# A change to a kernel

A Trainium2 kernel in raw Bass. Each change is traced through the code before it is run; then its result is given, and at the end why.

## The inputs

From the reference program:

~~~python
kernel_name = 'mk_decoder_postln_d1_seqx_r8_ee6d6b'
~~~

The reference program's inputs, by name, type and shape:

~~~text
x: float32 [2, 512, 128]
ctx_1024: float32 [2, 154, 128]
L0_attn_Wq: float32 [128, 128]
L0_attn_Wk: float32 [128, 128]
L0_attn_Wv: float32 [128, 128]
L0_attn_Wf: float32 [128, 16]
L0_attn_Wbet: float32 [128, 16]
L0_attn_Wo: float32 [128, 128]
L0_attn_delta: float32 [16]
L0_attn_lamb_params: float32 [128]
L0_attn_norm_weight: float32 [128]
L0_attn_gate_w1: float32 [128, 8]
L0_attn_gate_w2: float32 [8, 128]
L0_xattn_Wq: float32 [128, 128]
L0_xattn_bq: float32 [128]
L0_xattn_Wk: float32 [128, 128]
L0_xattn_bk: float32 [128]
L0_xattn_Wv: float32 [128, 128]
L0_xattn_bv: float32 [128]
L0_xattn_Wo: float32 [128, 128]
L0_xattn_bo: float32 [128]
L0_ffn_keys: float32 [16, 128]
L0_ffn_w1: float32 [16, 512, 128]
L0_ffn_b1: float32 [16, 512]
L0_ffn_w2: float32 [16, 128, 512]
L0_ffn_b2: float32 [16, 128]
L0_ffn_rw: float32 [16, 128]
L0_ffn_rb: float32 [16]
~~~

## The kernel

This version passes the check below. Parts that the changes do not touch are left out, as marked.

~~~python
from contextlib import ExitStack
import concourse.bass as bass
from concourse import mybir
F32 = mybir.dt.float32
F32R = mybir.dt.float32r
U32 = mybir.dt.uint32
ALU = mybir.AluOpType
ACT = mybir.ActivationFunctionType
AX = mybir.AxisListType
P = 128
B, S, D = 2, 512, 128
H, DH = 16, 8
TB = S // P
G = TB * H
NK = DH // 2 + 1
NR = NK + DH
# ... lines 17 to 19 left out
NQ = H // 4
E, F = 16, 512
FC = F // P
# ... lines 23 to 34 left out
def decoder_layer(nc, xTok, xT, ctxT, wqkv, wsmall, gw2, wo, cols, rowsb, xw, keysrw, b2, w1T, w2T, b1T, consts, gate_rows, out):
    ctx = ExitStack()
    with ctx:
# ... lines 38 to 47 left out
        PS = ctx.enter_context(nc.psum_tensor("PS", [P, 8, 512], F32))
# ... lines 49 to 152 left out
        kE = scratch[:, 4 * S - E:]
        scratch = Osb[:].rearrange("p q s -> p (q s)")
        kxS = scratch[:, 0:NQ * B * C].bitcast(F32R).rearrange("p (q n) -> p q n", q=NQ)
        ctxR = scratch[:, NQ * B * C:NQ * B * C + B * 4 * 32].rearrange("p (b a n) -> p b a n", b=B, a=4)
        names = """ld_x ld_first ld_attn ld_late kv_ready pool_set wrepv_ready w3_ready ctxR_ready lamb_ln lamb_ready
        wrep_ready k_ready q_ready zb_ready zf_ready gh_ready g2_ready ksum_ready ksq_ready kcp_ready ghc_ready beta_ready
        f_ready gate_ready qt_ready qsq_ready qcp_ready kinv_ready qinv_ready kvec_ready qss_ready kd_ready
        rep_ready rep_used rep_sb eliminated zeros_ready kk_ready tr_ready m_ready solved qsT_ready okv_ready oT_ready og_ready
        ogsq_ready ogms_ready ogr_ready attn_ready attny_ready stats_ready rstd_ready last_stats last_rstd x1_ready x1T_ready x1T_sb
        xq_ready qh_ready ql_ready ms_ready mx_ready nmx_ready nm_ready mh_ready qm_ready sc_ready p_ready pv_done
        ox_sb xt_ready on_ready onT_ready onT_sb xy_ready x2_ready x2T_ready x2H_ready x2L_ready lg_ready xsq_ready
        m_zero w4_diff w4_ready g_ready gT_ready gT_sb acc_in_ready acc_init keysq_ready key_ready kE_sb kx_ready kxH_ready kx_sb
        vx_ready vx_sb rc_ready ks_ready v_ready cE_ready kxS_ready ws_ready gslot_ready
        dve_chain act_chain pool_chain factors_ready factors_kept last_pivot last_rows solved_last second_factors second_kept w2s_ready high_ready high_dve low_ready yT_ready gate_product gated ld_gates accT_ready first_stats first_rstd first_rows h_ready gelu_ready y_ready y_sb last_y_ready kept_done acc_done out_done fin_ready"""
        s = {n: sem(n) for n in names.split()}
        ld_w1 = [sem(f"ld_w1_{i}") for i in range(2)]
        ld_w2 = [sem(f"ld_w2_{i}") for i in range(2)]
        ld_b1 = [sem(f"ld_b1_{i}") for i in range(2)]
        wh_ready = [sem(f"wh_ready_{i}") for i in range(2)]
        ld_gb = [sem(f"ld_gb_{i}") for i in range(2)]
        ld_w2s = [sem(f"ld_w2s_{i}") for i in range(E // 2 - 1)]
        block = ctx.enter_context(nc.Block())
        N_X, N_FIRST, N_ATTN, N_LATE = 2, 5, 11, 6
        FRONT = (["k", "q", "ksum", "zb", "zf", ("rep", 0), ("rep", 1), "gh", ("rep", 2), ("rep", 3), ("rep", 4), "g2",
                  "qT", ("rep", 5), ("rep", 6), "qss", ("rep", 7), ("tr", 0), ("tr", 1), ("rep", 8), ("tr", 2),
                  ("rep", 9), ("tr", 3), ("tr", 4), ("rep", 10), ("rep", 11), ("rep", 12)],
                 ["k", "q", "ksum", "zb", "zf", "qT", "gh", "qss", "g2"] + [("rep", n) for n in range(NR)]
                 + [("tr", d) for d in range(NK)])
        KEPT = 4
        FIRST_BANKS = {"k": 4, "q": 6, "ksum": 0, "zb": 1, "zf": 2, "gh": 5, "g2": 5, "qT": 7, "qss": 4}
        def front_bank(b, item):
            if isinstance(item, tuple):
                kind, n = item
                if b:
                    return 1 + n % 3 if kind == "rep" else (6, 7, 2, 3, 1)[n]
                return (3, 0, 1)[n % 3] if kind == "rep" else (7, 4)[n % 2]
            return FRONT[1].index(item) % 2 if b else FIRST_BANKS[item]
        def forget(b):
            return fgt[:] if b else PS[:, FIRST_BANKS["zf"], :]
        def factor_row(k):
            row = PS[:, 2 + k % 2, 0:(DH - k) * GV].rearrange("p (j g) -> p j g", g=GV)
            return row, PS[:, 2 + k % 2, DH * GV:(DH + 1) * GV]
        first_y = PS[:, 4, 0:DH * GV].rearrange("p (i g) -> p i g", g=GV)
        first_upd = PS[:, 5:8, :].rearrange("p b n -> p (b n)")
        def rep_copy(n):
            if n < KEPT + 5:
                return M[:].rearrange("p i j g -> p (i j g)")[:, (n - KEPT) * S:(n - KEPT + 1) * S]
            return (sq, qsq, beta, kinv)[n - KEPT - 5]
# ... lines 201 to 207 stand in the diff
            return PS[:, 4 + k % 2, 0:(DH - k) * G].rearrange("p (j g) -> p j g", g=G)
        second_upd = PS[:, 6:8, :].rearrange("p b n -> p (b n)")
        STATES = [(0, 0)] + [(d, wrapped) for d in range(1, NK - 1) for wrapped in (0, 1)] + [(NK - 1, 0)]
        def state_copy(m):
            d, wrapped = STATES[m]
            i0, i1 = (DH - d, DH) if wrapped else (0, min(DH - d, d if d == NK - 1 else DH))
            first = d if not wrapped else (DH - d)
            entries = M[:].rearrange("p i j g -> p (i j) g")[:, first:first + (i1 - i0 - 1) * (DH + 2) + 1:DH + 2, :]
            return d, entries, i0, i1
        def state_read(b, d):
            return NM * b + max(m for m in range(NM) if STATES[m][0] == d) + 1
        def front_read(item, b):
            if isinstance(item, tuple):
                kind, n = item
                if kind == "rep" and b and n >= KEPT:
                    return "rep_sb", n - KEPT + 1
                return ("rep_used", NR * b + n + 1) if kind == "rep" else ("m_ready", state_read(b, n))
            if item == "zf" and not b:
                return "kv_ready", DH
            return {"q": "qcp_ready", "qT": "qsq_ready", "qss": "qinv_ready", "k": "kcp_ready", "zb": "beta_ready",
                    "zf": "f_ready", "ksum": "kinv_ready", "gh": "ghc_ready", "g2": "gate_ready"}[item], b + 1
        def h_bank(b, n):
            if b == 0:
                return n if n < FC else n % 2
            return (0, 1, 6, 7)[n % 4]
        def y_bank(u):
            return 2 + u % 2
        TAIL = dict(solutions=25, head_outputs=26, head_squares=28, attn_projection=30, x1_rows=31,
                    x1_transposes=33, cross_queries=35, score_maxima=37, maxima=46, scores=48, head_rows=51,
                    norm_transposes=52, cross_projection=53, x2_rows=55, x2_transposes=57, logits=58,
                    weigh=59, gate_transposes=62, bias_rows=63)
        def maxima_tiles(q):
            k = q - TAIL["score_maxima"]
            if k in range(NQ * TB // 2):
                return range(2 * k, 2 * k + 1), range(2 * k + 1, 2 * k + 2)
            return (), ()
        LAST_BANKS = (3, 4, 5, 0)
        KEPT_Y = [Pt[:, 1, :], Pt[:, 2, :], Pt[:, 3, :], xT_sb[:, 0, :], xT_sb[:, 1, :],
                  x_sb[:, 0].rearrange("p t d -> p (t d)"), gateT[:, 0, :], fgt[:], kc[:]]
        NKEPT = len(KEPT_Y)
        TURNED = E - 2
        LAG = 3
        hidH = rounded("hidR", [P, 2, FC, S], "hid")[:, 1]
        hidL = rounded("OsbR", [P, FC, S], "Osb")
        AkkR, AkvR = rounded("AkkR", [P, DH, S], "Akk"), rounded("AkvR", [P, DH, S], "Akv")
        MR, PtR = rounded("MR", [P, DH, S], "M"), rounded("PtR", [P, FC, S], "Pt")
        Mf = M[:].rearrange("p i j g -> p (i j g)")[:, 0:DH * S].rearrange("p (h n) -> p h n", n=S)
        gate_bc = gateT
# ... lines 256 to 267 left out
        def _(sp):
# ... lines 269 to 289 left out
            sp.wait_ge(s["rep_sb"], NK - KEPT)
# ... lines 291 to 295 left out
            sp.wait_ge(s["rep_sb"], NR - KEPT)
# ... lines 297 to 301 left out
            for u in range(8, E):
# ... lines 303 to 306 left out
                elif u == E - 1:
# ... lines 308 to 337 left out
        def _(pe):
# ... lines 339 to 341 left out
            def keep_warm(bank, n):
                for _ in range(n):
                    mm(PS[:, bank, :], ident, xT_sb[:, 0, :], start=True, stop=True)
            def front(b, item):
# ... lines 346 to 351 left out
                elif b:
# ... lines 353 to 360 left out
                elif item == "qT":
                    inc(mm(o, wq, xt, start=True, stop=True), "qt_ready")
                elif item == "qss":
# ... lines 364 to 368 left out
                elif item == "k":
                    inc(mm(o, wqkv_sb[:, 1, :], xt, start=True, stop=True), "k_ready")
                elif item == "zb":
                    inc(mm(o, wfb[:, 1, :], xt, start=True, stop=True), "zb_ready")
                elif item == "zf":
                    inc(mm(o, wfb[:, 0, :], xt, start=True, stop=True), "zf_ready")
                elif item == "ksum":
                    pe.wait_ge(s["ksq_ready"], b + 1)
                    inc(mm(o, headones, sq, start=True, stop=True), "ksum_ready")
                elif item == "gh":
                    inc(mm(o[0:DH, :], gw1, xt, start=True, stop=True), "gh_ready")
                elif item == "g2":
                    pe.wait_ge(s["ghc_ready"], b + 1)
                    inc(mm(o, gw2_sb[:], gateh, start=True, stop=True), "g2_ready")
                elif item[0] == "rep":
# ... lines 384 to 398 left out
                pe.wait_ge(s["solved"], b + 1)
                for t in range(TB):
                    if b == 0 and t == GV // H:
                        pe.wait_ge(s["solved_last"], 1)
                    last = nc.tensor.transpose(PS[:, 4, t * P:(t + 1) * P], xsol[:, t * P:(t + 1) * P], ident)
                inc(last, "qsT_ready")
            def head_outputs(b, ns):
                for n in ns:
                    j = OUT_ORDER[n]
                    pe.wait_ge(s["okv_ready"], DH * b + n + 1)
                    inc(mm(PS[32 * (j // 2):32 * (j // 2) + 32, 5, :], sel[:, j % 2, :], Akv[:, j, :],
                           start=(j % 2 == 0), stop=(j % 2 == 1), tile_position=(0, 32 * (j // 2)),
                           skip_group_check=True), "oT_ready")
            def head_squares(b):
                pe.wait_ge(s["ogsq_ready"], b + 1)
                inc(mm(PS[:, 6, :], headones_j, osq[:], start=True, stop=True), "ogms_ready")
            def attn_projection(b):
                pe.wait_ge(s["attn_ready"], b + 1)
                for t in range(TB):
                    last = mm(PS[:, 7, t * P:(t + 1) * P], attn[:, t * P:(t + 1) * P], wo_sb[:],
                              start=True, stop=True)
                inc(last, "attny_ready")
            def x1_transposes(b):
                for t in range(TB):
                    pe.wait_ge(s["x1_ready"], TB * b + t + 1)
                    last = nc.tensor.transpose(PS[:, 4, t * P:(t + 1) * P], x1[:, t, :], ident)
                inc(last, "x1T_ready")
            def cross_queries(b):
                pe.wait_ge(s["x1T_sb"], b + 1)
                for qd in (1, 2, 3, 0):
                    inc(mm(PS[0:96, 4 + qd, :], w3[:, 0, qd, :, :].rearrange("p r n -> p (r n)"), x1T[:],
                           start=True, stop=True), "xq_ready")
            def score_maxima(b, ns):
                for n in ns:
                    t, qd = divmod(n, NQ)
                    if n < 2:
                        pe.wait_ge(s["ql_ready"], NQ * (b + 1))
                    else:
                        pe.wait_ge(s["mx_ready"], NQ * TB * b + n - 1)
                    for k in range(2):
                        last = mm(PS[:, 4 + 2 * (n % 2) + k, 0:2 * C], QS[0:96, qd, t * P:(t + 1) * P],
                                  KS[0:96, b, qd, 2 * k:2 * k + 2, :].rearrange("p h c -> p (h c)"),
                                  start=True, stop=True)
                    inc(last, "ms_ready")
            def maxima_transposes(b):
                pe.wait_ge(s["nmx_ready"], b + 1)
                for t in range(TB):
                    last = nc.tensor.transpose(PS[:, 4, t * P:(t + 1) * P], nmx[:, t, :], ident)
# ... lines 447 to 458 stand in the diff
            def rest_values(b, qd):
                if qd >= 2:
                    pe.wait_ge(s["ox_sb"], NQ * b + qd - 1)
                pe.wait_ge(s["p_ready"], 20 * b + 5 * qd + 1)
                inc(mm(PS[:, 4 + qd % 2, :], Vr[:, b, qd, :, :].rearrange("p a n -> p (a n)"),
                       prob[5 * qd % 8], start=True, stop=False, skip_group_check=True), "pv_done")
            def head_values(b, qd):
                pe.wait_ge(s["p_ready"], 20 * b + 5 * (qd + 1))
                for a in range(4):
                    inc(mm(PS[32 * a:32 * a + 32, 4 + qd % 2, :], Vm[:, b, 4 * qd + a, :], prob[(5 * qd + 1 + a) % 8],
# ... lines 469 to 476 stand in the diff
                    head_values(b, qd)
            def row_block(b, t, qd):
                return nc.tensor.transpose(PS[:, row_bank(b) + t, qd * P:(qd + 1) * P],
                                           Osb[:, qd, t * P:(t + 1) * P], ident)
            def early_rows(b):
                pe.wait_ge(s["p_ready"], 20 * b + 18)
                pe.wait_ge(s["ox_sb"], NQ * b + NQ - 1)
                for t in range(TB):
                    for qd in range(NQ - 1):
                        row_block(b, t, qd)
            def head_rows(b):
                pe.wait_ge(s["ox_sb"], NQ * (b + 1))
                for t in range(TB):
                    for qd in range(NQ - 1 if b == 0 else 0, NQ):
                        last = row_block(b, t, qd)
                    inc(last, "xt_ready")
            def norm_transposes(b):
                pe.wait_ge(s["on_ready"], b + 1)
                for t in range(TB):
                    last = nc.tensor.transpose(
                        PS[:, 4, t * P:(t + 1) * P],
                        On[:, t * H:(t + 1) * H, :].rearrange("p h k -> p (h k)"), ident)
                inc(last, "onT_ready")
            def cross_projection(b):
                pe.wait_ge(s["onT_sb"], b + 1)
                for t in range(TB):
                    last = mm(PS[:, 5, t * P:(t + 1) * P], OnT[:, t * P:(t + 1) * P], xwo, start=True, stop=True)
                inc(last, "xy_ready")
            def x2_transposes(b):
                for t in range(TB):
                    pe.wait_ge(s["x2_ready"], TB * b + t + 1)
                    last = nc.tensor.transpose(PS[:, 6, t * P:(t + 1) * P], x2[:, b, t, :], ident)
                inc(last, "x2T_ready")
            def logits(b):
                pe.wait_ge(s["rc_ready"], 1)
                pe.wait_ge(s["x2L_ready"], b + 1)
                for t in range(TB):
                    o, blk = PS[:, 7, t * E:(t + 1) * E], slice(t * P, (t + 1) * P)
                    mm(o, x2H[:, b, blk], rcH[:], start=True, stop=False)
                    mm(o, x2H[:, b, blk], rcL[:], start=False, stop=False)
                    last = mm(o, x2L[:, b, blk], rcH[:], start=False, stop=True)
                inc(last, "lg_ready")
            def gate_transposes(b):
                pe.wait_ge(s["g_ready"], b + 1)
                for t in range(TB):
                    last = nc.tensor.transpose(PS[0:E, 4, t * P:(t + 1) * P], gates[:, b * TB + t, :], ident)
                inc(last, "gT_ready")
            def bias_rows(b):
# ... lines 525 to 542 left out
            def context_keys(qds):
                for qd in qds:
                    if qd == 0:
                        pe.wait_ge(s["kE_sb"], 1)
                    elif qd == 1:
# ... lines 548 to 552 left out
            def up_chunk(b, u, c):
# ... lines 554 to 558 left out
                elif b == 1 and n >= 2 * FC:
                    pe.wait_ge(s["low_ready"], n - 2 * FC + 1)
                elif b == 1 and n >= FC:
# ... lines 562 to 566 left out
            def down_block(b, u, t):
                if t == 0:
                    pe.wait_ge(ld_w2[u % 2], 16 * ((E * b + u) // 2 + 1))
                    pe.wait_ge(s["gelu_ready"], FC * (E * b + u + 1))
                    if 2 <= E * b + u < NKEPT + 2:
                        pe.wait_ge(s["y_sb"], u - 1)
                    elif E * b + u >= 2:
                        pe.wait_ge(s["acc_done"], TB * (E * b + u - 1 - NKEPT))
                for c in range(FC):
                    last = mm(PS[:, y_bank(u), t * P:(t + 1) * P],
                              hid[:, u % 2, c, t * P:(t + 1) * P], w2_sb[:, u % 2, c, :],
                              start=(c == 0), stop=(c == FC - 1))
                if t == TB - 1:
                    inc(last, "y_ready")
            def turned_down(m):
                u, c = 1 + m // FC, m % FC
                pe.wait_ge(s["low_ready"], m + 1)
                if c == 0:
                    pe.wait_ge(s["w2s_ready"], u)
                    if u <= 2:
                        pe.wait_ge(s["acc_done"], TB * (E + u - 1 - NKEPT))
# ... lines 588 to 590 left out
                o = PS[:, y_bank(u), :]
# ... lines 592 to 597 left out
                    last = nc.tensor.transpose(PS[:, 2, t * P:(t + 1) * P], accT[:, t * P:(t + 1) * P], ident)
                inc(last, "accT_ready")
            def last_block(t):
                if t == 0:
                    pe.wait_ge(ld_w2[1], 16 * (E // 2 + 1))
                    pe.wait_ge(s["gelu_ready"], 2 * FC * E)
                for c in range(FC):
                    last = mm(PS[:, LAST_BANKS[t], t * P:(t + 1) * P], hid[:, 1, c, t * P:(t + 1) * P],
                              w2_sb[:, 1, c, :], start=(c == 0), stop=(c == FC - 1))
                inc(last, "last_y_ready")
            pe.wait_ge(s["zeros_ready"], 1)
            for _ in range(3):
                mm(PS[:, 7, :], zeros[:, 0:P], zeros, start=True, stop=True)
            pe.wait_ge(s["ld_x"], 16 * N_X)
            for item in FRONT[0][:2]:
                front(0, item)
            pe.wait_ge(s["ld_first"], 16 * (N_FIRST - N_X))
            pe.wait_ge(s["wrep_ready"], 1)
            for item in FRONT[0][2:5]:
                front(0, item)
            pe.wait_ge(s["wrep_ready"], 2 * NK)
            for item in FRONT[0][5:11]:
                front(0, item)
            pe.wait_ge(s["ld_attn"], 16 * (N_ATTN - N_FIRST))
            for item in FRONT[0][11:]:
                front(0, item)
                if item == ("tr", 4):
                    context_values()
                elif item == ("rep", 10):
                    context_keys(range(2))
                elif item == ("rep", 11):
                    context_keys(range(2, NQ))
            for item in FRONT[1][:9]:
                front(1, item)
            pe.wait_ge(s["kx_sb"], NQ)
            front(1, ("rep", 0))
            pe.wait_ge(s["factors_kept"], DH - 1)
            front(1, ("rep", 1))
            pe.wait_ge(s["eliminated"], 1)
            keep_warm(5, 2)
            solutions(0)
            head_outputs(0, range(DH))
            front(1, ("rep", 2))
            head_squares(0)
            front(1, ("rep", 3))
            attn_projection(0)
            front(1, ("rep", 4))
            front(1, ("rep", 5))
            keep_warm(5, 2)
# ... lines 647 to 660 stand in the diff
                scores(0, i)
            for i in range(20):
                if i == 19:
                    early_rows(0)
                cross_step(0, i)
            head_rows(0)
            front(1, ("tr", 0))
            front(1, ("tr", 1))
            norm_transposes(0)
            front(1, ("tr", 2))
            cross_projection(0)
            front(1, ("tr", 3))
            front(1, ("tr", 4))
            keep_warm(0, 2)
            x2_transposes(0)
            pe.wait_ge(s["rep_used"], 2 * NR)
            pe.wait_ge(s["m_ready"], 2 * NM)
            pe.wait_ge(s["ws_ready"], 1)
            pe.wait_ge(s["x2H_ready"], 1)
            for c in range(2):
                mm(PS[:, h_bank(0, c), :], w1H[:, 0, c * P:(c + 1) * P], x2H[:, 0, :], start=True, stop=False)
                mm(PS[:, h_bank(0, c), :], w1L[:, 0, c * P:(c + 1) * P], x2H[:, 0, :], start=False, stop=False)
            pe.wait_ge(s["x2L_ready"], 1)
            for c in range(2):
                inc(mm(PS[:, h_bank(0, c), :], w1H[:, 0, c * P:(c + 1) * P], x2L[:, 0, :], start=False, stop=True), "h_ready")
            logits(0)
            for c in range(2, FC):
                up_chunk(0, 0, c)
            tail = {TAIL["solutions"]: [solutions], TAIL["head_outputs"]: [lambda b: head_outputs(b, range(0, 4))],
                    TAIL["head_outputs"] + 1: [lambda b: head_outputs(b, range(4, DH))],
                    TAIL["head_squares"]: [head_squares], TAIL["attn_projection"]: [attn_projection],
                    TAIL["x1_transposes"]: [x1_transposes], TAIL["cross_queries"]: [cross_queries],
                    TAIL["maxima"]: [maxima_transposes], TAIL["head_rows"]: [head_rows],
                    TAIL["norm_transposes"]: [norm_transposes], TAIL["cross_projection"]: [cross_projection],
                    TAIL["x2_transposes"]: [x2_transposes], TAIL["logits"]: [logits],
                    TAIL["gate_transposes"]: [gate_transposes], TAIL["bias_rows"]: [bias_rows]}
            for q in range(E * FC):
                if q == GATES_0:
                    gate_transposes(0)
                if q == GATES_0 + 1:
# ... lines 701 to 709 stand in the diff
                            down_block(0, u - 1, 1 + i // 10)
                        if i in (3, 13):
                            up_chunk(0, u, i // 10)
                if not 0 <= q - TAIL["scores"] < 2:
                    up_chunk(*divmod(u, E), c)
                score_maxima(1, maxima_tiles(q)[0])
                if q == TAIL["scores"]:
                    down_block(0, u - 1, 3)
                if not 0 <= q - TAIL["scores"] < FC:
                    down_block(0, u - 1, c)
                for part in tail.get(q, ()):
                    part(1)
                score_maxima(1, maxima_tiles(q)[1])
            for m in range(TURNED * FC):
                up_chunk(1, 1 + m // FC, m % FC)
                if m < FC:
                    down_block(1, 0, m)
                if m >= LAG:
                    turned_down(m - LAG)
            for c in range(FC):
                up_chunk(1, E - 1, c)
                if c < LAG:
                    turned_down(TURNED * FC - LAG + c)
            turned_sums()
            for t in range(TB):
                last_block(t)
        @block.scalar
        def _(act):
            A = nc.scalar.activation
            count = {}
            def step(ins, name="act_chain"):
                ins.then_inc(s[name], 1)
                count[name] = count.get(name, 0) + 1
                act.wait_ge(s[name], count[name])
            def copy(dst, src, name):
                step(nc.scalar.copy(dst, src), name)
            def norm_tables(norm):
                nc.scalar.preload_act_table_set(LNEXP)
                norm(1)
            def rsqrt(dst, src, name, scale=1.0, eps=L2_EPS):
                step(A(dst, src, ACT.Ln, bias=epst[:, 0:1] if eps == L2_EPS else epst[:, 1:2], scale=scale))
                step(A(dst, dst, ACT.Exp, scale=-0.5), name)
            def query_norms(b):
                act.wait_ge(s["qss_ready"], b + 1)
                rsqrt(qinv[:, b, :], PS[:, front_bank(b, "qss"), 0:G], "qinv_ready")
            def factors(ks):
                for k in ks:
                    row, _ = factor_row(k)
# ... lines 758 to 760 left out
            def front(b):
                bank = {x: PS[:, front_bank(b, x), :] for x in FRONT[b]}
                act.wait_ge(s["k_ready"], b + 1)
                step(A(sq, bank["k"], ACT.Square), "ksq_ready")
                if b:
                    act.wait_ge(s["kv_ready"], DH * b)
                    nc.scalar.copy(kbeta, bank["k"]).then_inc(s["kcp_ready"], 1)
                act.wait_ge(s["ksum_ready"], b + 1)
                rsqrt(kinv, bank["ksum"], "kinv_ready")
                if b:
                    act.wait_ge(s["q_ready"], b + 1)
                    copy(qtok, bank["q"], "qcp_ready")
                    factors(range(0, 1))
                act.wait_ge(s["zb_ready"], b + 1)
                step(A(beta, bank["zb"], ACT.Sigmoid), "beta_ready")
                act.wait_ge(s["zf_ready"], b + 1)
                step(A(forget(b), bank["zf"], ACT.Sigmoid, bias=delta_col), "f_ready")
                if b:
                    factors(range(1, 2))
                act.wait_ge(s["gh_ready"], b + 1)
                copy(gateh, bank["gh"][0:DH, :], "ghc_ready")
                if b:
                    act.wait_ge(s["qt_ready"], b + 1)
                    step(A(qsq, bank["qT"], ACT.Square), "qsq_ready")
                    factors(range(2, 4))
                act.wait_ge(s["g2_ready"], b + 1)
                step(A(gateT[:, b, :], bank["g2"], ACT.Sigmoid), "gate_ready")
                if not b:
                    act.wait_ge(s["qt_ready"], b + 1)
                    step(A(qsq, bank["qT"], ACT.Square), "qsq_ready")
                else:
                    factors(range(4, 5))
                nc.scalar.preload_act_table_set(LNEXP)
            def right_sides(b):
                dst = M[:, :, DH, :]
                if b == 0:
                    act.wait_ge(s["m_zero"], 1)
                    act.wait_ge(s["q_ready"], 1)
                    copy(dst, PS[:, front_bank(0, "q"), :].rearrange("p (g i) -> p i g", i=DH), "qcp_ready")
                else:
                    act.wait_ge(s["rep_used"], NR + KEPT + 5)
                    copy(dst, qtok.rearrange("p (g i) -> p i g", i=DH), "act_chain")
            def regularised(b):
                act.wait_ge(s["lamb_ready"], 1)
                act.wait_ge(s["kk_ready"], NK * b + 1)
                step(A(Akk[:, 0, :], Akk[:, 0, :], ACT.Identity, bias=lamb[:]), "kd_ready")
            def states(b, ms=range(NM)):
                for m in ms:
                    d, entries, i0, i1 = state_copy(m)
                    act.wait_ge(s["tr_ready"], NK * b + d + 1)
                    copy(entries, PS[:, front_bank(b, ("tr", d)), :].rearrange("p (g i) -> p i g", i=DH)[:, i0:i1, :],
                         "m_ready")
            def head_squares(b):
                act.wait_ge(s["og_ready"], b + 1)
                step(A(osq[:], og[:], ACT.Square), "ogsq_ready")
            def head_norms(b):
                act.wait_ge(s["ogms_ready"], b + 1)
                rsqrt(orr[:], PS[:, 6, :], "ogr_ready", scale=1.0 / DH, eps=NORM_EPS)
            def layer_rstd(n):
                act.wait_ge(s["stats_ready"], n)
                rsqrt(rstd[:], mv[:, :, 1], "rstd_ready", eps=NORM_EPS)
            def x1_columns(b):
                act.wait_ge(s["x1T_ready"], b + 1)
                copy(x1T[:], PS[:, 4, :], "x1T_sb")
            def cross_queries(b):
                for n, qd in enumerate((1, 2, 3, 0)):
                    act.wait_ge(s["xq_ready"], NQ * b + n + 1)
                    step(A(QS[0:96, qd, :], PS[0:96, 4 + qd, :], ACT.Identity, bias=cols_sb[0:96, 3 + qd:4 + qd]),
                         "qh_ready")
            def maxima(b):
                act.wait_ge(s["nm_ready"], b + 1)
                act.wait_ge(s["v_ready"], B)
                copy(mh[96:P, :], PS[96:P, 4, :], "mh_ready")
            def exps(b, i):
                act.wait_ge(s["sc_ready"], 20 * b + i + 1)
                if (b, i) == (1, 1):
                    act.wait_ge(s["kept_done"], 3 * TB)
                if i >= 8:
                    act.wait_ge(s["pv_done"], 20 * b + i - 7)
                step(A(prob[i % 8], PS[:, score_bank(b, i), :], ACT.Exp, scale=SM_SCALE), "p_ready")
            def norm_columns(b):
                act.wait_ge(s["onT_ready"], b + 1)
                copy(OnT[:], PS[:, 4, :], "onT_sb")
            def token_squares(b):
                act.wait_ge(s["x2_ready"], TB * (b + 1))
# ... lines 846 to 855 stand in the diff
                    copy(rep_copy(n), PS[:, front_bank(b, ("rep", n)), :], "rep_sb")
            def x2_columns(b):
                act.wait_ge(s["x2T_ready"], b + 1)
                copy(x2H[:, b, :], PS[:, 6, :], "x2H_ready")
            def top_weights(b):
                act.wait_ge(s["w4_diff"], b + 1)
                step(A(w4[:], w4[:], ACT.Exp), "w4_ready")
            def gate_columns(b):
                act.wait_ge(s["gT_ready"], b + 1)
                copy(gatesT, PS[0:E, 4, :], "gT_sb")
            def gelu_chunk(b, u, c):
                n = FC * u + c
                act.wait_ge(s["h_ready"], FC * E * b + n + 1)
                if c == 0:
                    act.wait_ge(ld_b1[u % 2], 16 * ((E * b + u) // 2 + 1))
                    if 2 <= E * b + u <= E:
                        act.wait_ge(s["y_ready"], E * b + u - 1)
                if (b, u) == (1, E - 1):
                    act.wait_ge(s["yT_ready"], TURNED * FC - FC + c + 1)
                if (b, u, c) == (0, 1, 2):
                    act.wait_ge(s["kv_ready"], 2 * DH)
                A(hid[:, u % 2, c, :], PS[:, h_bank(b, n), :], ACT.Gelu, bias=b1_sb[:, u % 2, c:c + 1]).then_inc(
                    s["gelu_ready"], 1)
            def turned_gelu(m):
                u, c = 1 + m // FC, m % FC
                n, h = FC * E + FC + m, PS[:, h_bank(1, FC + m), :]
                act.wait_ge(s["h_ready"], n + 1)
                if c == 0:
                    act.wait_ge(ld_b1[u % 2], 16 * ((E + u) // 2 + 1))
                A(h, h, ACT.Gelu, bias=b1_sb[:, u % 2, c:c + 1]).then_inc(s["gelu_ready"], 1)
                if not rounded_by_vector(m):
                    act.wait_ge(s["gelu_ready"], n + 1)
                    act.wait_ge(s["yT_ready"], m - LAG) if m > LAG else act.wait_ge(s["y_ready"], E)
                    nc.scalar.copy(hidH[:, c, :], h).then_inc(s["high_ready"], 1)
            nc.scalar.preload_act_table_set(LNEXP)
            act.wait_ge(s["pool_set"], 1)
            act.wait_ge(s["ld_first"], 16 * (N_FIRST - N_X))
            step(A(softtmp[:], lamb_col, ACT.Abs))
            step(A(softtmp[:], softtmp[:], ACT.Exp, scale=-1.0))
            step(A(softtmp[:], softtmp[:], ACT.Ln, bias=1.0), "lamb_ln")
            front(0)
            right_sides(0)
            act.wait_ge(s["ld_late"], 16 * N_LATE)
            step(A(keysq[:], keysrw_sb[:, 0, :], ACT.Square), "keysq_ready")
            query_norms(0)
            regularised(0)
            states(0)
            def context_keys(qds):
                for qd in qds:
                    act.wait_ge(s["kx_ready"], qd + 1)
                    A(kxS[0:96, qd, :], PS[0:96, 6 - qd % 2, 0:B * C], ACT.Identity,
                      bias=cols_sb[0:96, 3 + NQ + qd:4 + NQ + qd]).then_inc(s["kxH_ready"], 1)
                    step(A(kx[32:64, qd, :], PS[32:64, 6 - qd % 2, 0:B * C], ACT.Identity,
                           bias=cols_sb[32:64, 3 + NQ + qd:4 + NQ + qd]), "kx_sb")
            act.wait_ge(s["key_ready"], 1)
            copy(kE, PS[:, 6, 0:E], "kE_sb")
            act.wait_ge(s["vx_ready"], 1)
            copy(vx.rearrange("p k b n -> p (k b n)"), PS[:, 5, :], "vx_sb")
            context_keys(range(NQ))
            front(1)
# ... lines 916 to 925 stand in the diff
            def rest_keys(b):
                act.wait_ge(s["act_chain"], count["act_chain"])
                copy(Kr[:, b, :, :, 0:CR].rearrange("p q a n -> p (q a) n"),
                     f(KS[:, b, :, :, P:C]).rearrange("p q a n -> p (q a) n"), "ks_ready")
            score_keys(0, range(NQ))
            rest_keys(0)
            head_squares(0)
            head_norms(0)
            score_keys(1, range(2))
# ... lines 935 to 952 stand in the diff
            def second_factors(k):
                act.wait_ge(s["second_factors"], k + 1)
                copy(U[:, k, k:, :], second_row(k), "second_kept")
            def kept_outputs(u):
                act.wait_ge(s["y_ready"], u + 1)
                copy(KEPT_Y[u], PS[:, y_bank(u), :], "y_sb")
            for c in range(FC):
                gelu_chunk(0, 0, c)
            tail = {TAIL["head_outputs"] + 1: [head_squares],
                    TAIL["head_squares"]: [lambda b: norm_tables(head_norms), lambda b: top_weights(0)],
                    TAIL["x1_rows"]: [lambda b: norm_tables(lambda b: layer_rstd(3))], TAIL["x1_transposes"]: [x1_columns],
                    TAIL["cross_queries"]: [cross_queries], TAIL["maxima"]: [maxima],
                    TAIL["norm_transposes"]: [norm_columns],
                    TAIL["x2_rows"]: [lambda b: norm_tables(lambda b: layer_rstd(4))],
                    TAIL["x2_transposes"]: [x2_columns, token_squares],
                    TAIL["weigh"]: [top_weights], TAIL["gate_transposes"]: [gate_columns]}
            for q in range(E * FC):
                u, c = divmod(q + FC, FC)
                if q == GATES_0:
                    gate_columns(0)
                if q == TAIL["scores"]:
                    for i in range(20):
                        exps(1, i)
                gelu_chunk(*divmod(u, E), c)
                if q in SECOND_KEPT:
                    second_factors(SECOND_KEPT[q])
                if q % FC == 0 and q // FC in range(1, NKEPT + 1):
                    kept_outputs(q // FC - 1)
                for part in tail.get(q, ()):
                    part(1)
            for m in range(TURNED * FC):
                turned_gelu(m)
            for c in range(FC):
                gelu_chunk(1, E - 1, c)
            nc.scalar.preload_act_table_set(LNEXP)
            act.wait_ge(s["first_stats"], 1)
            step(A(rstd0[:], mv0[:, :, 1], ACT.Ln, bias=epst[:, 1:2], scale=1.0))
            step(A(rstd0[:], rstd0[:], ACT.Exp, scale=-0.5), "first_rstd")
            for t in range(TB):
                act.wait_ge(s["last_stats"], t + 1)
                step(A(rstd[:, t:t + 1], mv[:, t, 1:2], ACT.Ln, bias=epst[:, 1:2], scale=1.0))
                step(A(rstd[:, t:t + 1], rstd[:, t:t + 1], ACT.Exp, scale=-0.5), "last_rstd")
        @block.gpsimd
        def _(pool):
            Gp = nc.gpsimd
            count = {}
            def step(ins, name="pool_chain"):
                ins.then_inc(s[name], 1)
# ... lines 1001 to 1102 left out
        def _(dve):
# ... lines 1104 to 1142 left out
            def product(b, n, dst):
                if b and n >= KEPT:
                    dve.wait_ge(s["rep_sb"], n - KEPT + 1)
                    replicated = rep_copy(n)
                else:
                    dve.wait_ge(s["rep_ready"], NR * b + n + 1)
                    replicated = PS[:, front_bank(b, ("rep", n)), :]
                emit(V.tensor_tensor(dst, (kc if n < NK else kbeta)[:], replicated, ALU.mult), "rep_used")
            def recurrence(b, n, added):
                dve.wait_ge(s["rep_used"], NR * b + n + 1)
# ... lines 1153 to 1159 left out
            def products(*ns):
                for n in ns:
# ... lines 1162 to 1164 left out
            def recurrences(*ns):
                for n in ns:
                    recurrence(1, n, places[n % 3])
            def scans(b):
                product(b, 0, places[0])
                for n in range(NR):
                    if n < NR - 1:
# ... lines 1172 to 1174 left out
                    if n == NR - 1:
# ... lines 1176 to 1189 left out
            def eliminate_first(k):
# ... lines 1191 to 1195 left out
                elif k >= 2:
# ... lines 1197 to 1282 left out
            def score_maxima(b, ns):
                for n in ns:
# ... lines 1285 to 1287 left out
                    heads = nmx[:, t, 96 + 8 * qd:100 + 8 * qd].rearrange("p (k h) -> p k h", k=2)
                    tile = PS[:, k:k + 2, 0:2 * C].rearrange("p k (h c) -> p k h c", h=2)
                    (step if n == NQ * TB - 1 else emit)(
                        V.tensor_reduce(heads, tile, AX.X, ALU.max, negate=True), "mx_ready")
# ... lines 1292 to 1340 left out
            def sums_done(kept, units):
                dve.wait_ge(s["kept_done"], TB * kept)
                dve.wait_ge(s["acc_done"], TB * units)
# ... lines 1344 to 1349 left out
            def start_sums(b):
                dve.wait_ge(s["acc_in_ready"], b + 1)
                if b == 0:
                    sums_done(NKEPT, direct[0])
                tt(flat(acc[:, b]), flat(x2[:, b]), PS[:, 5, :], ALU.add, "acc_init")
            def accumulate(b, u, gate):
                dve.wait_ge(s["y_ready"], E * b + u + 1)
                for t in range(TB):
                    V.scalar_tensor_tensor(acc[:, b, t, :], PS[:, y_bank(u), t * P:(t + 1) * P],
                                           gate[:, t:t + 1], acc[:, b, t, :], ALU.mult, ALU.add).then_inc(
                                               s["acc_done"], 1)
# ... lines 1361 to 1429 left out
            tail = {TAIL["solutions"]: [outputs], TAIL["head_outputs"] + 1: [gated, lambda b: choose(0)],
                    TAIL["head_squares"]: [head_normed, lambda b: weigh(0)],
                    TAIL["attn_projection"]: [attn_residual, lambda b: accumulate_kept(0)],
                    TAIL["x1_rows"]: [x1_rows, lambda b: accumulate_kept(1)],
                    TAIL["x1_transposes"]: [lambda b: accumulate_kept(2)], TAIL["cross_queries"]: [cross_queries], TAIL["maxima"]: [maxima],
                    TAIL["head_rows"]: [head_rows], TAIL["cross_projection"]: [cross_residual],
                    TAIL["x2_rows"]: [x2_rows], TAIL["x2_transposes"]: [x2_low], TAIL["logits"]: [keep_logits, choose],
                    TAIL["weigh"]: [weigh], GATES_0 + 2: [lambda b: start_sums(0)], TAIL["bias_rows"]: [start_sums]}
            for q in range(E * FC):
# ... lines 1439 to 1444 left out
                if q % FC == 0 and u >= NKEPT:
                    sums_done(3 if q <= TAIL["scores"] else NKEPT, direct[0])
                    accumulate(0, u, gates[:, 0:TB, u])
                    direct[0] += 1
                if q == TAIL["scores"]:
# ... lines 1450 to 1453 left out
            sums_done(NKEPT, direct[0])
            accumulate(0, E - 1, gates[:, 0:TB, E - 1])
            def first_rows_stats():
                sums_done(NKEPT, E - NKEPT)
# ... lines 1458 to 1471 left out
            def gate_product(u):
                dve.wait_ge(s["yT_ready"], FC * u)
                dve.wait_ge(ld_gb[u % 2], 16 * ((u + 1) // 2))
                y = PS[:, y_bank(u), :]
                V.tensor_tensor(accT if u == 1 else y, y, gate_bc[:, u % 2, :], ALU.mult).then_inc(
                    s["gated" if u == 1 else "gate_product"], 1)
            def gate_sum(u):
                if u > 1:
                    dve.wait_ge(s["gate_product"], u - 1)
                    dve.wait_ge(s["gated"], u - 1)
                    V.tensor_tensor(accT, accT, PS[:, y_bank(u), :], ALU.add).then_inc(s["gated"], 1)
# ... lines 1483 to 1495 left out
            dve.wait_ge(s["acc_done"], TB * (E + 1 - NKEPT))
# ... lines 1497 to 1503 left out
            for t in range(TB):
                dve.wait_ge(s["last_y_ready"], t + 1)
                V.scalar_tensor_tensor(acc[:, 1, t, :], PS[:, LAST_BANKS[t], t * P:(t + 1) * P],
                                       gates[:, TB + t, E - 1:E], acc[:, 1, t, :], ALU.mult, ALU.add).then_inc(
                                           s["acc_done"], 1)
                dve.wait_ge(s["acc_done"], TB * (E + 1 - NKEPT) + t + 1)
# ... lines 1510 to 1573 left out
~~~

## The check

Each version is built for the chip and then run in the instruction-level simulator with its race detector on. The run must end, and the outputs must be finite and agree with the reference within bounds. A version can fail by a data race, a semaphore race, a deadlock, NaN or inf, wrong values, a read of memory that it has not written, or a refusal by the build. The simulator fills memory that was never written with NaN and refuses most reads of bytes that still belong to an earlier tile. The race detector takes semaphore waits and drains, with what follows from them, as order. Queue order serves between TensorE's matmuls and transposes, except in the row-tile case below; on another engine it does not order a compute instruction's write after an earlier compute instruction's read, whatever the distance. It also counts as data races, when nothing orders them, two engines on one PSUM bank and 32-partition quadrant, reads included; two matmuls from different row tiles of one tiling mode into one bank and quadrant; and two Pool instructions in which different Q7 cores both read or both write the same 16 partitions, the cores being counted from each operand's start partition. A wait on an engine's compute instruction covers its earlier compute instructions. Most reads of SBUF or PSUM bytes last written under another tensor's name are refused, padding included.

## Change 1, to the kernel above

~~~diff
--- before.py
+++ after.py
@@ -201,7 +201,9 @@
         def row_bank(b):
             return 4 * b
         def score_bank(b, i):
-            return (6, 7, 0)[i % 3] if b == 0 else 6 + i % 2
+            if b == 0:
+                return (6, 7, 0)[i % 3]
+            return 6 + i % 2 if i < 4 else (y_bank(1), 6, 7)[(i - 4) % 3]
         IN_PSUM = 5
         SECOND_KEPT = {5: 0, 9: 1, 12: 2, 16: 3, 17: 4}
         def second_row(k):
@@ -447,12 +449,14 @@
                 inc(last, "nm_ready")
             def scores(b, i):
                 qd, st = divmod(i, 5)
-                ahead = 3 - b
+                ahead = 3 if b == 0 or i > 4 else 2
                 if i == 0:
                     pe.wait_ge(s["qm_ready"], 2 * b + 1)
                 elif i == 5:
                     pe.wait_ge(s["qm_ready"], 2 * b + 2)
-                if i >= ahead:
+                if b and i == 4:
+                    pe.wait_ge(s["acc_done"], TB * (TAIL["scores"] // FC - NKEPT))
+                elif i >= ahead:
                     pe.wait_ge(s["p_ready"], 20 * b + i - ahead + 1)
                 keys = Kr[:, b, qd, :, :].rearrange("p a n -> p (a n)") if st == 0 else KS[:, b, qd, st - 1, 0:P]
                 inc(mm(PS[:, score_bank(b, i), :], keys, QS[:, qd, :], start=True, stop=True), "sc_ready")
@@ -469,8 +473,11 @@
                            start=False, stop=True, tile_position=(0, 32 * a), skip_group_check=True), "pv_done")
             def cross_step(b, i):
                 qd, st = divmod(i, 5)
-                if i < 17 + b:
-                    scores(b, i + 3 - b)
+                ahead = 3 if b == 0 or i > 2 else 2
+                if i + ahead < 20:
+                    scores(b, i + ahead)
+                if b and i == 2:
+                    scores(b, 5)
                 if st == 0:
                     rest_values(b, qd)
                 elif st == 4:
@@ -647,14 +654,14 @@
             x1_transposes(0)
             cross_queries(0)
             pe.wait_ge(s["ks_ready"], 1)
-            early = {1: ("rep", 6), 3: ("rep", 7), 5: ("rep", 8), 7: ("rep", 9), 9: ("rep", 10), 11: ("rep", 11),
-                     13: ("rep", 12)}
+            early = {1: ("rep", 6), 3: ("rep", 7), 5: ("rep", 8), 7: ("rep", 9), 9: ("rep", 10)}
             for n in range(NQ * TB):
                 score_maxima(0, (n,))
                 if n in early:
                     front(1, early[n])
             maxima_transposes(0)
-            keep_warm(5, 2)
+            front(1, ("rep", 11))
+            front(1, ("rep", 12))
             pe.wait_ge(s["v_ready"], 1)
             pe.wait_ge(s["gate_ready"], 2)
             for i in range(3):
@@ -701,9 +708,9 @@
                     bias_rows(0)
                 u, c = divmod(q + FC, FC)
                 if q == TAIL["scores"]:
+                    down_block(0, u - 1, 0)
                     scores(1, 0)
                     scores(1, 1)
-                    down_block(0, u - 1, 0)
                     for i in range(20):
                         cross_step(1, i)
                         if i in (8, 18):
@@ -846,10 +853,10 @@
                 for t in range(TB):
                     step(A(osq[:, t * P:(t + 1) * P], x2[:, b, t, :], ACT.Square, accum_out=xsq[:, t:t + 1]),
                          "xsq_ready")
-            def rep_copies(b):
+            def rep_copies(b, ns):
                 act.wait_ge(s["solved"], b)
                 act.wait_ge(s["solved_last"], b)
-                for n in range(KEPT, NR):
+                for n in ns:
                     if n == KEPT + 5:
                         act.wait_ge(s["kvec_ready"], b + 1)
                     act.wait_ge(s["rep_ready"], NR * b + n + 1)
@@ -916,10 +923,10 @@
             factors(range(5, 6))
             query_norms(1)
             factors(range(6, DH - 1))
-            def score_keys(b, qds):
+            def score_keys(b, qds, heads=range(4)):
                 act.wait_ge(s["kxS_ready"], 1)
                 for qd in qds:
-                    for a in range(4):
+                    for a in heads:
                         A(KS[:, b, qd, a, :], f(kxS[:, qd, b * C:(b + 1) * C]), ACT.Copy,
                           scale=hmask[:, qd, a:a + 1]).then_inc(s["act_chain"], 1)
                         count["act_chain"] += 1
@@ -935,18 +942,27 @@
             layer_rstd(1)
             x1_columns(0)
             cross_queries(0)
-            score_keys(1, range(2, NQ))
-            rest_keys(1)
+            rep_copies(1, range(KEPT, 6))
+            score_keys(1, (2,), range(2))
+            rep_copies(1, (6,))
+            score_keys(1, (2,), range(2, 4))
+            rep_copies(1, range(7, 9))
+            score_keys(1, (3,), range(2))
+            rep_copies(1, (9,))
+            score_keys(1, (3,), range(2, 4))
+            rep_copies(1, (10,))
             regularised(1)
-            rep_copies(1)
             maxima(0)
             for i in range(20):
                 exps(0, i)
+                if i in (7, 12):
+                    rep_copies(1, (11 + i // 12,))
             right_sides(1)
             states(1, range(3))
             norm_columns(0)
             states(1, range(3, NM))
             layer_rstd(2)
+            rest_keys(1)
             x2_columns(0)
             nc.scalar.preload_act_table_set(GELU_SET)
             token_squares(0)
~~~

### Trace

1. Hunks in order.
   - `score_bank`: for b=1 and i≥4 it uses (3,6,7) instead of 6,7.
   - `scores`: b=1 look-ahead is 3 from i=5; i=4 waits on `acc_done`.
   - `cross_step`: issues scores by the new look-ahead, with an extra `scores(b, 5)` at i=2.
   - PE front: rep 11 and 12 move from inside the maxima to after `maxima_transposes(0)`; `keep_warm(5, 2)` goes.
   - PE tail: `down_block(0, u - 1, 0)` moves above `scores(1, 0)`.
   - ACT: `rep_copies` takes `ns` and `score_keys` takes `heads`.
   - ACT order: copies 4..10 interleave with keys, `regularised(1)` follows them, copies 11 and 12 sit in the exps, `rest_keys(1)` follows `layer_rstd(2)`.

2. Is each score of batch 1 issued once, in order? Before the steps: 0, 1. Step 0 issues 2, step 1 issues 3, step 2 issues 4 then 5, step 3 issues 6, and step 16 issues 19. Step 17 gives 20, so none. Batch 0 has ahead 3, so steps 0..16 issue 3..19. Twenty each, in order; the n-th `sc_ready` still means score n-1.

3. Does a score overwrite an unread bank? Banks for i=0..9 are 6,7,6,7,3,6,7,3,6,7, and i=19 is 3.
   - i=2 waits `p_ready` 21 (exp 0, bank 6); i=3 waits 22 (exp 1, bank 7).
   - i=5 waits 20+5-3+1=23 (exp 2, bank 6); i=6 waits 24 (exp 3, bank 7); i=7 waits 25 (exp 4, bank 3).
   - i=19 waits 37, which is exp 16, the previous user of bank 3.
   Each wait names exactly the prior reader.

4. Is bank 3 free at i=4? `y_bank(11)` is 3 and `y_bank(12)` is 2. At q=48, u=13, so the block being computed is unit 12, in bank 2. Unit 11 was finished at q=47. `acc_done` must reach 4*(12-9)=12. Units 0..8 are the kept ones, counted in `kept_done`; direct units 9, 10, 11 give 4 each, so 12 means that unit 11 has been read. That is the same arithmetic as `down_block`'s wait for unit 13: 4*(13-1-9)=12.

5. Can that wait hang? DVE's loop ends at `direct` unit 14, with unit 15 after it, so q=48 carries `accumulate(0, 11, ...)`, standing before the `if q == TAIL["scores"]` part. It needs `y_ready` 12, from q=47, and `sums_done(3, 2)`: `kept_done` 12 and `acc_done` 8. `accumulate_kept(2)` is in the tail at q=33. None of these needs score 4.

6. Who next writes bank 3? `down_block(0, 13, 0)` at q=52. It needs exp 19's read finished. `head_values(1, 3)` waits `p_ready` 20+20=40 at step 19, ahead of it on PE, so exp 19 is complete. During the steps, blocks t=1,2 of unit 12 go to bank 2, up chunks to banks 0 and 1, values to 4 and 5. `head_rows(1)` writes 4..7 at q=51, after the same wait.

7. Can the moved `down_block(0, 12, 0)` stall the scores for ever? It wants `gelu_ready` 4*13=52. ACT runs `gelu_chunk(0, 12, 3)` at q=47, before the exps of q=48, and gives 52. `acc_done` 8 comes from units 9 and 10. No exp is needed.

8. Prob slots: `exps` from i=8 still waits `pv_done` 20+i-7, so slot reuse does not depend on the look-ahead. With scores further ahead, exps can only start sooner; the slot guard stays.

9. Rep banks, batch 1: 1+n%3 puts rep 6..12 in 1,2,3,1,2,3,1. `front_read` names `rep_sb` n-3 for n≥4. Rep 7 needs 1, rep 8 needs 2, rep 9 needs 3, rep 10 needs 4, rep 11 needs 5 (rep 8 copied), rep 12 needs 6. The lines in `front` that emit these waits are left out. ACT copies 4..10 before `maxima(0)`, reaching `rep_sb` 7, so the counts can be met.

10. Are all copies made once in order? (4,5), 6, (7,8), 9, 10, then i=7 gives 11+0=11 and i=12 gives 11+1=12. That is nine, so SP's wait of NR-KEPT=9 is met. The `kvec_ready` condition at n=9 still triggers.

11. `early_rows(0)` writes banks 0..3. Are reps 10, 11, 12 (banks 2, 3, 1) read by then? It waits `p_ready` 18. Copy 12 stands after exp 12 on ACT, and `copy` waits on its own `rep_sb`; a wait on exp 17 covers it. Bank 0 last held score 17, also covered. Scores(0) use 6, 7, 0 and values use 4, 5, so no clash while reps 11 and 12 sit in 3 and 1.

12. Does copy 12 close a cycle with DVE? Exp 12 needs `pv_done` 5, all of qd 0, and score 12, issued at PE step 9. Up to step 9 `rest_values` has qd 0 and 1, neither waiting on `ox_sb`; the first such wait is at step 10. So even if DVE runs products 11 and 12 before its `ox_sb` copies, copy 12 arrives. If DVE ran them before the work behind `qm_ready` there would be a cycle; those DVE lines are left out and nothing printed shows that.

13. `regularised(1)` after copy 9's `kvec_ready` 2: it needs `kk_ready` 6. Rep 0's product is read from PSUM, not from a copy. The `kvec_ready` producer is left out; no printed line ties it to `kd_ready` 2.

14. `score_keys(1, ...)`: qd 2 heads 0,1 then 2,3; qd 3 the same; with the earlier `range(2)`, all sixteen slices are written. `kxS` aliases `Osb`; its last read stands before `maxima(0)` and the exps, so `pv_done` through `p_ready` still covers it before an output copy lands there.

15. `rest_keys(1)` later: its wait on the full `act_chain` count covers the key writes. Readers of `Kr[:, 1]` are scores(1) in the tail. PE prints only `ks_ready` 1, but `qm_ready` 3 follows from batch 1's `xq`/`qh_ready` on ACT, after the copy. A left-out wait for `ks_ready` 2 before batch 0's rows would hang; none is printed.

16. Removing `keep_warm(5, 2)` takes no wait with it; it only filled bank 5 with discarded products. Values later start with `start=True` there, and the Trainium skill's PSUM page says that such a matmul clears the bits and overwrites.

17. Weighing: the riskiest new access is score 4's write of bank 3, closed by `acc_done` 12, with exp 19's read closed by `p_ready` 40. The late copies 11 and 12 are closed by `p_ready` 18 for `early_rows`. The remaining risk is a hang through left-out DVE or Pool order; the printed lines show none. The forecast is a pass.

Verdict before the run: it passes the check (chance of passing: 75 in 100).

### Result

The version passed the check.

## Why change 1 passed

A near version failed with a data race:

~~~text
PsumBankConflict: PSUM bank conflict (core 0): Activation READ(PS) and the earlier PE WRITE(PS) both use PSUM bank 3, partitions 0-31, and nothing orders them: the earlier instruction is PE instruction #201 and engine Activation is only synchronized with PE instructions through #189.
Prior Instruction I-649 :  PE Matmult out=[dt.float32@PS_set+1792:[[4096, 128], [1, 128]]] in=[dt.float32@const_sb_set:[[480, 128], [1, 128]], dt.float32@Osb_set+1408:[[2048, 128], [1, 128]]] start_tensor_calc=True stop_tensor_calc=True is_transpose=True tile_size=(128, 128) tile_position=(0, 0) 
[cut]
~~~

From that version to this one:

~~~diff
--- before.py
+++ after.py
@@ -956,5 +956,6 @@
             for i in range(20):
                 exps(0, i)
-            rep_copies(1, range(11, NR))
+                if i in (7, 12):
+                    rep_copies(1, (11 + i // 12,))
             right_sides(1)
             states(1, range(3))
~~~

The change issues `front(1, ("rep", 11))` and `front(1, ("rep", 12))` before the cross steps of batch 0. By `1 + n % 3` they sit in banks 3 and 1, and ACT must copy them out. `early_rows(0)` then overwrites banks 0 to 3 after waiting only for `p_ready` 18 and `ox_sb` 3. `p_ready` 18 is exp 17.

In this version `if i in (7, 12): rep_copies(1, (11 + i // 12,))` puts copy 11 after exp 7 and copy 12 after exp 12. Both precede exp 17 on ACT, so the wait covers both reads. By the stated check, a wait on an engine's compute instruction covers its earlier compute instructions.

The near version ran `rep_copies(1, range(11, NR))` after exp 19. Score 19 is issued at cross step 16, before `early_rows(0)`, so nothing ACT waits for by then covers those transposes. The printed PE write fits exactly: `PS_set+1792` is bank 3, column 256, and `Osb_set+1408` is qd 2, t 3 of `row_block`. The Activation read is not printed; it is likely copy 11, the bank-3 one. The message reports that no order exists between the two. The Trainium skill's PSUM page gives the same bank and quadrant rule, and the copy could also take row data instead of the replicated product; neither is run on a chip.

The trace in hindsight. Step 11 decided it: `early_rows` waits for exp 17, and copies 11 and 12 stand before it. The closing step also named these copies beside score 4's write of bank 3. The pass settles, for the simulator, the doubts of steps 12, 13 and 15: no cycle through DVE, no hang at `regularised(1)`, and none from the later `rest_keys(1)`. Those steps rested on left-out DVE or PE lines. Step 5's unit numbering of the DVE loop and step 9's emitted rep waits also rested on left-out lines.

To carry over. When a PSUM evacuation is moved later on one engine, find the next writer of its bank and check that the count it waits for is reached after the evacuation, not before it.
